# A change to a kernel

A Trainium2 kernel in raw Bass. Each change is traced through the code before it is run; then its result is given, and at the end why.

## The inputs

From the reference program:

~~~python
kernel_name = 'mk_seq_postln_d1_jaxref_r4_970e31'
~~~

The reference program's inputs, by name, type and shape:

~~~text
L0_attn_x: float32 [4, 1024, 256]
L0_attn_Wq: float32 [256, 16, 64]
L0_attn_bq: float32 [16, 64]
L0_attn_Wk: float32 [256, 16, 64]
L0_attn_bk: float32 [16, 64]
L0_attn_Wv: float32 [256, 16, 64]
L0_attn_bv: float32 [16, 64]
L0_attn_Wo: float32 [16, 64, 256]
L0_attn_bo: float32 [256]
L0_ffn_w_ln1: float32 [256]
L0_ffn_w_ln2: float32 [256]
L0_ffn_W_kvd: float32 [256, 64]
L0_ffn_W_qd: float32 [256, 64]
L0_ffn_W_ku: float32 [64, 128]
L0_ffn_W_qu: float32 [64, 128]
L0_ffn_W_vu: float32 [64, 256]
L0_ffn_W_ropeq: float32 [64, 128]
L0_ffn_W_ropek: float32 [256, 128]
L0_ffn_W_o: float32 [256, 256]
L0_ffn_Wg_s: float32 [256, 256]
L0_ffn_Wu_s: float32 [256, 256]
L0_ffn_Wd_s: float32 [256, 256]
L0_ffn_Wg_r: float32 [7, 256, 256]
L0_ffn_Wu_r: float32 [7, 256, 256]
L0_ffn_Wd_r: float32 [7, 256, 256]
L0_ffn_W_router: float32 [256, 7]
L0_ffn_routing_bias: float32 [7]
~~~

## The kernel

This version passes the check below. Parts that the changes do not touch are left out, as marked.

~~~python
from contextlib import ExitStack
import concourse.bass as bass
import concourse.mybir as mybir
import numpy as np
ALU = mybir.AluOpType
ACT = mybir.ActivationFunctionType
AX = mybir.AxisListType
F32 = mybir.dt.float32
# ... lines 9 to 14 stand in the diff
HALF = 512
NH = S // HALF
HEADS, HD = 16, 64
PAIRS = HEADS * HD // P
LN_EPS = 1e-5
Z_EPS = 1e-6
DMA = 16
def linear_attention(nc, x, Wq, bq, Wk, bk, Wv, bv, Wo, bo, x1):
    XW = D + 1
    STEPS = PAIRS + 3
    ring_x = []
    for s in range(STEPS):
        if s < PAIRS:
            ring_x.append(("kx", s))
        if s >= 3:
            ring_x.append(("m", s - 3))
    ring_x += [("out", t) for t in range(ST)]
    X_OF = {use: i for i, use in enumerate(ring_x)}
    XN = len(ring_x)
    XP = PAIRS
    TK = ST // 2
    KN = ST * NH
    AN = TK + KN
    assert XN % 2 == 0 and AN % 2 == 0 and XP % 2 == 0
    with ExitStack() as ctx:
        def sb(name, shape, dt=F32):
            return ctx.enter_context(nc.sbuf_tensor(name, shape, dt))
        def ps(name):
            return ctx.enter_context(nc.psum_tensor(name, [P, HALF], F32))
        def sem(name):
            return ctx.enter_context(nc.semaphore(name))
        wq_hi, wq_lo, wk_hi, wk_lo = (sb(n, [P, DC, HEADS * HD], F32R) for n in ("wq_hi", "wq_lo", "wk_hi", "wk_lo"))
        wv = sb("wv", [P, DC, HEADS * HD])
        wo = sb("wo", [P, PAIRS, D])
        ident = sb("ident1", [P, P])
        bq_c = sb("bq_c", [P, PAIRS])
        bq1_c = sb("bq1_c", [P, PAIRS])
        bv_c = sb("bv_c", [P, PAIRS])
        bk1 = sb("bk1", [P, HEADS * HD])
        bo_b = sb("bo_b", [P, D])
        neg1 = sb("neg1", [P, 1])
        bvwo = sb("bvwo", [P, PAIRS, D])
        xs = sb("xs", [P, ST, XW])
        xT_hi, xT_lo = sb("xT_hi", [P, DC, S], F32R), sb("xT_lo", [P, DC, S], F32R)
        qf = sb("qf", [P, PAIRS, S])
        kf = sb("kf", [P, ST, HEADS * HD])
        wq, wk = qf[:, 0:DC, :], kf[:, 0:DC, :]
        ke, ku = sb("ke", [P, 4, HALF]), sb("ku", [P, 4, HALF])
        qe, qu = ke, ku
        kx = sb("kx", [P, PAIRS, XW])
        kxT = sb("kxT", [P, 2, DC, P])
        kvT = sb("kvT", [P, 2, P])
        mm = kx[:, :, 0:D]
        ksb = sb("ksb", [P, PAIRS, 32])
        den = sb("den", [P, HALF // 2])
        z = sb("z", [P, HALF // 2])
        z_hi = sb("z_hi", [P, HALF // 2], F32R)
        zc = sb("zc", [P, HALF // 2], F32R)
        lo_rows = sb("lo_rows", [P, 1])
        pick = sb("pick", [P, PAIRS, 4, P], F32R)
        res = sb("res", [P, ST, D])
        h = res
        bvr = res[:, 0:4, :].rearrange("p s (a d) -> p (s a) d", d=P)
        bst = sb("bst", [P, ST, 6])
        mv = sb("mv", [P, ST, 2])
        ve, rstd, mhalf = sb("ve", [P, ST]), sb("rstd", [P, ST]), sb("mhalf", [P, ST])
        eps = sb("eps", [P, ST])
        psA = [ps(f"psA{i}") for i in range(2)]
        psQ = [ps(f"psQ{i}") for i in range(2)]
        psX = [ps(f"psX{i}") for i in range(2)]
        psT, psV = ps("psT"), ps("psV")
        k_in, q_in, o_in = sem("k_in"), sem("q_in"), sem("o_in")
# ... lines 87 to 89 left out
        const_ready, pick_step = sem("const_ready"), sem("pick_step")
# ... lines 91 to 134 left out
        def _(pool):
            pool.memset(ident[:], 0.0).then_inc(const_ready, 1)
# ... lines 137 to 144 left out
            pool.affine_select(out=ident[:], in_=ident[:], compare_op=ALU.not_equal, fill=1.0, base=0,
# ... lines 146 to 151 left out
            for part in range(2):
                for i in range(2):
                    cols = pick[:, :, :, HD * i:HD * i + HD]
                    pool.wait_ge(pick_step, 6 + 2 * part + i)
                    pool.affine_select(out=cols, in_=cols, compare_op=ALU.not_equal, fill=1.0, base=-(HEADS * part + i),
                                       pattern=[[-2, PAIRS], [-32, 4], [0, HD]], channel_multiplier=1).then_inc(pick_step, 1)
            pool.wait_ge(o_in, 4 * DMA)
            def batch(b, last):
                pool.wait_ge(r_in, b * DMA + DMA)
                pool.tensor_tensor(res[:], res[:], bo_b[:].unsqueeze(1).broadcast_to([P, ST, D]),
                                   ALU.add).then_inc(r_ready, 1)
                pool.wait_ge(mv_ready, b * ST + ST)
                pool.tensor_tensor(ve[:], mv[:, :, 1], eps[:], ALU.add).then_inc(rs_step, 1)
# ... lines 165 to 170 left out
        def _(act):
            act.sem_inc(q_free, 2)
            def k_exp(b):
                for n in range(KN):
                    act.wait_ge(a_used, b * AN + (TK + n + 1))
                    nc.scalar.activation(ke[:, n % 4, :], ku[:, n % 4, :], ACT.Exp, bias=neg1[:]).then_inc(e_ready, 1)
                    if isinstance(b, int) and b == 0 and n == KN // 2:
# ... lines 178 to 216 left out
        def _(dve):
            dve.sem_inc(qe_free, 4)
            def turned_x(b):
                for n in range(TK):
                    dve.wait_ge(a_ready, b * AN + (n + 1))
                    cols, src = slice(n * 256, (n + 1) * 256), psA[n % 2][:].rearrange("p (c t) -> p c t", c=DC)
# ... lines 223 to 227 left out
            dve.tensor_scalar(bk1[:], bk1[:], 1.0, None, ALU.add).then_inc(bias_ready, 1)
# ... lines 229 to 231 left out
            def other_weights():
                dve.wait_ge(w_hi_ready, 2)
                dve.tensor_tensor(wq_lo[:], wq, wq_hi[:], ALU.subtract).then_inc(w_lo_ready, 1)
                dve.tensor_scalar(bq1_c[:], bq_c[:], 1.0, None, ALU.add).then_inc(bias_ready, 1)
# ... lines 236 to 246 left out
            def k_features(b, z_of=None):
# ... lines 248 to 254 left out
                for n in range(KN):
# ... lines 256 to 259 left out
                    dve.tensor_tensor(ku[:, n % 4, :], psA[(TK + n) % 2][:], bk1[:, cols], ALU.add).then_inc(a_used, 1)
# ... lines 261 to 271 left out
            def batch(b, last):
# ... lines 273 to 277 left out
                for i, (what, p) in enumerate(ring_x[:2 * PAIRS]):
# ... lines 279 to 281 left out
                    else:
                        dve.scalar_tensor_tensor(mm[:, p, :], bvwo[:, p, :], kx[:, p, D:XW], psX[i % 2][:, 0:D],
                                                 ALU.mult, ALU.add).then_inc(x_used, 1)
# ... lines 285 to 288 left out
                dve.tensor_scalar(den[:], psV[:, 0:HALF // 2], Z_EPS, None, ALU.add).then_inc(z_step, 1)
# ... lines 290 to 294 left out
                dve.scalar_tensor_tensor(zc[:], z_hi[:].bitcast(F32), lo_rows[:], z[:], ALU.mult, ALU.add).then_inc(zc_ready, 1)
# ... lines 296 to 304 left out
                for t in range(ST + 2):
                    if t < ST:
                        i = X_OF[("out", t)]
                        dve.wait_ge(x_ready, b * XN + (XP + i + 1))
                        dve.tensor_tensor(h[:, t, :], psX[i % 2][:, 0:D], res[:, t, :], ALU.add).then_inc(x_used, 1)
# ... lines 310 to 328 left out
        def _(pe):
# ... lines 330 to 336 left out
            def turn_x(b, first, pairs=range(TK)):
                pe.wait_ge(x_in, b * DMA + DMA)
                for n in pairs:
                    if not (first and n < 2):
                        pe.wait_ge(a_used, b * AN + (n - 1))
                    for c in range(DC):
                        for j in range(2):
                            at = (c * 2 + j) * P
                            last = pe.transpose(psA[n % 2][:, at:at + P], xs[:, 2 * n + j, c * P:(c + 1) * P], ident[:])
# ... lines 346 to 356 left out
            def k_product(b, z_of=None):
                for n in range(KN):
# ... lines 359 to 361 left out
                    product(psA[(TK + n) % 2][:], lambda c: xT_hi[:, c, tok], lambda c: xT_lo[:, c, tok],
# ... lines 363 to 374 left out
            def batch(b, last_batch):
# ... lines 376 to 382 left out
                for s in range(STEPS):
# ... lines 384 to 390 left out
                    if 0 <= s - 1 < PAIRS:
# ... lines 392 to 395 left out
                        for c in range(DC):
                            last = pe.transpose(psT[:, c * P:(c + 1) * P], kx[:, p, c * P:(c + 1) * P], ident[:])
# ... lines 398 to 446 left out
QK_ROWS = 96
RMS_EPS = 1e-5
VW = 32
def latent_projections(nc, x1, w_ln1, W_kvd, W_qd, W_ku, W_qu, W_vu, W_ropeq, W_ropek, rope, qp, kp, v_dram):
# ... lines 451 to 454 left out
    with ExitStack() as ctx:
        def sb(name, shape, dt=F32):
            return ctx.enter_context(nc.sbuf_tensor("lp_" + name, shape, dt))
        def sem(name):
            return ctx.enter_context(nc.semaphore("lp_" + name))
        ident = sb("ident2", [P, P])
# ... lines 461 to 475 left out
        part = sb("part", [P, 4, 3, S], BF16)
# ... lines 477 to 481 left out
        const_ready, w_ready = sem("const2_ready"), sem("w2_ready")
# ... lines 483 to 488 left out
        def _(sp):
# ... lines 490 to 507 left out
            def batch(b, last):
                def store(j):
# ... lines 510 to 512 left out
                    for i in range(3):
                        sp.dma_start(dst[b, i, rows, :], part[:, j, i, :]).then_inc(part_out[j], DMA)
# ... lines 515 to 531 left out
        def _(pool):
            pool.memset(w_v[:], 0.0).then_inc(const_ready, 1)
            pool.memset(w_up[:], 0.0).then_inc(const_ready, 1)
            pool.memset(ident[:], 0.0).then_inc(const_ready, 1)
# ... lines 536 to 541 left out
            pool.affine_select(out=ident[:], in_=ident[:], compare_op=ALU.not_equal, fill=1.0, base=0,
                               pattern=[[-1, P]], channel_multiplier=1).then_inc(const_ready, 1)
            def norm(b):
# ... lines 545 to 549 left out
                pool.tensor_tensor(rms[:], rms[:], eps[:], ALU.add).then_inc(rms_step, 1)
            def batch(b, last):
                for j in range(4):
# ... lines 553 to 555 left out
                    pool.tensor_tensor(part[:, j, 2, :], r1[:, j, :], part[:, j, 1, :], ALU.subtract).then_inc(l_ready, 1)
# ... lines 557 to 561 left out
        def _(act):
# ... lines 563 to 574 left out
            def high(b, j, src):
                act.wait_ge(part_out[j], b * PARTS + 1)
                nc.scalar.copy(part[:, j, 0, :], src).then_inc(h_ready, 1)
# ... lines 578 to 602 left out
        def _(dve):
# ... lines 604 to 618 left out
            def normalise(b):
# ... lines 620 to 622 left out
                if not (isinstance(b, int) and b == 0):
# ... lines 624 to 627 left out
            def rotate(b, i, use):
# ... lines 629 to 635 left out
                dve.tensor_tensor(rot[:, i, :], t1[:], t2[:], ALU.add).then_inc(rot_ready, 1)
            def split(b, j, src, rel):
                dve.wait_ge(h_ready, b * 4 + (j + 1))
                dve.wait_ge(part_out[j], b * PARTS + 1)
                dve.tensor_tensor(r1[:, j, :], src, part[:, j, 0, :], ALU.subtract).then_inc(rel, 1)
            def middle(b, j):
                dve.tensor_copy(part[:, j, 1, :], r1[:, j, :]).then_inc(m_ready, 1)
# ... lines 643 to 649 left out
                middle(b, KR)
                if not last:
                    normalise(b + 1)
                split(b, Q, ring[NOPEQ % 3][:], dve_rel)
                dve.wait_ge(dve_rel, b * 4 + 4)
                middle(b, Q)
                rotate(b, 1, ROPEQ)
                split(b, QR, rot[:, 1, :], r1_ready)
                dve.wait_ge(r1_ready, b * 2 + 2)
                middle(b, QR)
            with dve.Fori(0, B - 1) as b:
                batch(b, False)
            batch(B - 1, True)
        @block.tensor
        def _(pe):
            pe.wait_ge(const_ready, 9)
            def transposes(b, first):
                pe.wait_ge(xn_ready, b * ST + ST)
                for i in range(2):
                    if not first:
                        if i == 0:
                            pe.wait_ge(act_rel, (b - 1) * 5 + 5)
                        else:
                            pe.wait_ge(dve_rel, (b - 1) * 4 + 4)
                    for c in range(DC):
                        for s in range(4):
                            at = c * HALF + s * P
                            last = pe.transpose(ring[(TR0 + i) % 3][:, at:at + P], xn[:, 4 * i + s, c * P:(c + 1) * P], ident[:])
                    last.then_inc(pe_done, 1)
            transposes(0, True)
            pe.wait_ge(w_ready, 7)
            def project(use, pairs):
                for h in range(NH):
                    cols = slice(h * HALF, (h + 1) * HALF)
                    for i, (w, src) in enumerate(pairs):
                        last = pe.matmul(ring[3 if use == LATENT else use % 3][:, cols], w, src[:, cols], start=i == 0, stop=i == len(pairs) - 1)
                last.then_inc(pe_done, 1)
            def batch(b, last_batch):
                pe.wait_ge(act_rel, b * 5 + 2)
                project(LATENT, [(w_lat[:, c, :], xT[:, c, :]) for c in range(DC)])
                project(ROPEK, [(w_rk[:, c, :], xT[:, c, :]) for c in range(DC)])
                pe.wait_ge(act_rel, b * 5 + 3)
                project(NOPEK, [(w_up[:, 0, :], lat[:])])
                for i in range(2):
                    if i == 0:
                        pe.wait_ge(dve_rel, b * 4 + 1)
                    if i == 1:
                        pe.wait_ge(dve_rel, b * 4 + 2)
                    for s in range(4):
                        at = (4 * i + s) * P
                        last = pe.matmul(ring[(VAL0 + i) % 3][:, s * D:(s + 1) * D], lat[:, at:at + P], w_v[:],
                                         start=s % 2 == 0, stop=s % 2 == 1, skip_group_check=True)
                    last.then_inc(pe_done, 1)
                pe.wait_ge(dve_rel, b * 4 + 3)
                project(NOPEQ, [(w_up[:, 1, :], lat[:])])
                pe.wait_ge(act_rel, b * 5 + 4)
                project(ROPEQ, [(w_up[:, 2, :], lat[:])])
                if not last_batch:
                    transposes(b + 1, False)
            with pe.Fori(0, B - 1) as b:
                batch(b, False)
            batch(B - 1, True)
def rope_table():
    inv = (1.0 / np.float32(10000.0) ** (np.arange(0, ROPE_W, 2, dtype=np.float32) / np.float32(ROPE_W))).astype(np.float32)
    angle = np.arange(S, dtype=np.float32)[None, :] * np.concatenate([inv, inv])[:, None]
    sign = np.where(np.arange(ROPE_W) < ROPE_W // 2, -1, 1).astype(np.float32)[:, None]
    return np.stack([np.cos(angle), np.sin(angle) * sign]).astype(np.float32)
GH = 4
NG = MH // GH
HI, MID, LO = range(3)
ROWS = QK_ROWS + 3
# ... lines 721 to 726 stand in the diff
    LOAD = 7 * DMA
    def at(b, g, per, n):
        return b * (NG * per) + (g * per + n)
    with ExitStack() as ctx:
        def sb(name, shape, dt=F32):
            return ctx.enter_context(nc.sbuf_tensor("sm_" + name, shape, dt))
        def sem(name):
            return ctx.enter_context(nc.semaphore("sm_" + name))
        qs = [sb(f"qs{i}", [ROWS, GH, S], BF16) for i in range(NG)]
        ks = [sb(f"ks{i}", [ROWS, GH, S], BF16) for i in range(NG)]
# ... lines 737 to 743 stand in the diff
        mx = [sb(f"mx{i}", [P, 2, ST, GH]) for i in range(2)]
        neg = [sb(f"neg{i}", [P, GH * ST]) for i in range(2)]
        rem = [sb(f"rem{i}", [P, GH * ST]) for i in range(2)]
        nb = [sb(f"nb{i}", [P, 3, GH * ST], BF16) for i in range(2)]
        mt = [sb(f"mt{i}", [QK_ROWS, P], BF16) for i in range(2)]
        yb = [sb(f"yb{i}", [P, HALF]) for i in range(2)]
        psA = [ctx.enter_context(nc.psum_tensor(f"sm_psMax{i}", [P, 2, HALF], F32)) for i in range(2)]
        psB = [ctx.enter_context(nc.psum_tensor(f"sm_psS{i}", [P, HALF], F32)) for i in range(3)]
        psO = ctx.enter_context(nc.psum_tensor("psO", [P, HALF], F32))
        psM = psA[0]
        load_in = [sem(f"load_in{i}") for i in range(NG)]
        m_in = sem("m_in")
        clear_ready, cleared = sem("clear_ready"), sem("cleared")
        y_out = [sem(f"y_out{i}") for i in range(2)]
        const_ready, ones_ready = sem("const3_ready"), sem("ones_ready")
        max_ready, max_used = sem("max_ready"), sem("max_used")
        mx_ready, neg_step = sem("mx_ready"), sem("neg_step")
        mt_ready, mt_copied = sem("mt_ready"), sem("mt_copied")
        s_ready, e_ready = sem("s_ready"), sem("exp_ready")
        y_turn = sem("y_turn")
        pv_done, y_copied = sem("pv_done"), sem("y_copied")
        block = ctx.enter_context(nc.Block())
        @block.sync
        def _(sp):
            for i in range(2):
                sp.sem_inc(y_out[i], 1)
            def load(b, g):
                b, g = (b, g) if g < NG else (b + 1, g - NG)
                def rows(src, part, n, same):
                    f = src[b, part].rearrange("(d h) t -> d h t", h=MH)[:, GH * g:GH * g + GH, :]
                    if n == 1:
                        return f.rearrange("d h t -> d (h t)")
                    if same:
                        return f.rearrange("d h t -> d (h t)").unsqueeze(0).broadcast_to([n, MHD, GH * S])
                    return src[b, part:part + n].rearrange("c (d h) t -> c d h t", h=MH)[:, :, GH * g:GH * g + GH, :]\
                        .rearrange("c d h t -> c d (h t)")
                for dst, src, same in ((qs[g], qp, True), (ks[g], kp, False)):
                    for lo, n, part in ((0, 3, HI), (48, 2, MID if same else HI), (80, 1, LO if same else HI)):
                        sp.dma_start(dst[lo:lo + 16 * n].rearrange("p h t -> p (h t)"),
                                     rows(src, part, n, same)).then_inc(load_in[g], DMA)
                sp.dma_start(vp[g][:], v_dram[b].rearrange("(i t) c -> t i c", t=P)[
                    :, :, g * GH * VW:(g + 1) * GH * VW]).then_inc(load_in[g], DMA)
            def store_maxima(b, g):
                sp.wait_ge(mt_copied, at(b, g, 1, 2))
                dst, src = qs[(g + 1) % NG], mt[(g + 1) % 2]
                for part in range(3):
                    sp.dma_start(dst[QK_ROWS + part:QK_ROWS + part + 1].rearrange("p h (i t) -> p (h i) t", t=P),
                                 src[part * 32:(part + 1) * 32, :]).then_inc(m_in, DMA)
            def store_y(b, g, qh):
                sp.wait_ge(y_copied, at(b, g, 2, qh + 1))
                sp.sem_inc(y_turn, 1)
                sp.dma_start(y_dram[b, qh, g], yb[qh][:]).then_inc(y_out[qh], DMA)
            for g in range(3):
                load(0, g)
            store_maxima(0, -1)
            def group(b, g, last):
                if not (last and g == NG - 1):
                    sp.wait_ge(pv_done, at(b, g, SN, 3))
                if not (last and g > 0):
                    load(b, g + 3)
                store_y(b, g, 0)
                if not (last and g == NG - 1):
                    store_maxima(b, g)
                store_y(b, g, 1)
            with sp.Fori(0, B - 1) as b:
                for g in range(NG):
                    group(b, g, False)
            sp.wait_ge(clear_ready, 1)
            for rows in slots:
                n_rows = rows.shape[0] // P
                sp.dma_start(rows.rearrange("(n p) d -> p n d", p=P),
                             clear[:].unsqueeze(1).broadcast_to([P, n_rows, D])).then_inc(cleared, DMA)
            for g in range(NG):
                group(B - 1, g, True)
            for i in range(2):
                sp.wait_ge(y_out[i], B * NG * DMA + 1)
            sp.wait_ge(cleared, len(slots) * DMA)
        @block.gpsimd
        def _(pool):
            pool.memset(clear[:], 0.0).then_inc(clear_ready, 1)
            pool.memset(zero[:], 0.0).then_inc(const_ready, 1)
            pool.memset(ident[:], 0.0).then_inc(const_ready, 1)
            pool.memset(mask[:], 0.0).then_inc(const_ready, 1)
            pool.memset(mask_t[:], 0.0).then_inc(const_ready, 1)
# ... lines 828 to 834 stand in the diff
            pool.wait_ge(const_ready, 7)
            for i in range(NG):
                pool.memset(ks[i][QK_ROWS:ROWS], 1.0).then_inc(ones_ready, 1)
                pool.wait_ge(ones_ready, i + 1)
            def negate(b, g, par):
                def done(n):
                    return at(b, g, 5, n)
                pool.wait_ge(mx_ready, at(b, g, 1, 1))
                pool.tensor_tensor(neg[par][:].rearrange("p (j i) -> p j i", j=GH), zero[:].rearrange("p (j i) -> p j i", j=GH),
                                   mx[par][:, 0].rearrange("p i j -> p j i"), ALU.subtract).then_inc(neg_step, 1)
                pool.wait_ge(neg_step, done(1))
                pool.tensor_tensor(nb[par][:, HI], neg[par][:], zero[:], ALU.add).then_inc(neg_step, 1)
                pool.wait_ge(neg_step, done(2))
                pool.tensor_tensor(rem[par][:], neg[par][:], nb[par][:, HI], ALU.subtract).then_inc(neg_step, 1)
                pool.wait_ge(neg_step, done(3))
                pool.tensor_tensor(nb[par][:, MID], rem[par][:], zero[:], ALU.add).then_inc(neg_step, 1)
                pool.wait_ge(neg_step, done(4))
                pool.tensor_tensor(nb[par][:, LO], rem[par][:], nb[par][:, MID], ALU.subtract).then_inc(neg_step, 1)
            negate(0, 0, 0)
            def group(b, g, last):
                if not (last and g == NG - 1):
                    negate(b, g + 1, (g + 1) % 2)
            with pool.Fori(0, B - 1) as b:
                for g in range(NG):
                    group(b, g, False)
            for g in range(NG):
                group(B - 1, g, True)
        @block.vector
        def _(dve):
            dve.sem_inc(max_used, 2)
            def unit(b, g, u):
                g, par = g, g % 2
                i, jj, part = Y_UNITS[u]
                if u == 0 and not (isinstance(b, int) and b == 0 and g < 2):
# ... lines 869 to 876 stand in the diff
                                      ALU.max).then_inc(mx_ready, 1)
            for u in range(UN):
                unit(0, 0, u)
            for u in range(UN // 2):
                unit(0, 1, u)
            def group(b, g, last):
                for k in range(SN):
                    ahead, us = (1, (12 + 2 * k, 13 + 2 * k)) if k < 6 else (2, (2 * k - 12, 2 * k - 11))
                    if not (last and g + ahead >= NG):
                        for u in us:
                            unit(b, g + ahead, u)
            with dve.Fori(0, B - 1) as b:
                for g in range(NG):
                    group(b, g, False)
            for g in range(NG):
                group(B - 1, g, True)
        @block.scalar
        def _(act):
            act.sem_inc(e_ready, 3)
            def copy_maxima(b, g):
                par = (g + 1) % 2
                act.wait_ge(mt_ready, at(b, g, 1, 2))
                nc.scalar.copy(mt[par][:], psM[0:QK_ROWS, 0, 0:P]).then_inc(mt_copied, 1)
            def copy_y(b, g, qh):
                act.wait_ge(pv_done, at(b, g, SN, (SN if qh else 4) + 3))
                act.wait_ge(y_out[qh], at(b, g, DMA, 1))
                nc.scalar.copy(yb[qh][:], psO[:]).then_inc(y_copied, 1)
            copy_maxima(0, -1)
            def group(b, g, first, last):
                for k, (qh, i) in enumerate(Y_STEPS):
                    q0 = max(HALF * qh, P * i)
                    n = HALF * (qh + 1) - q0
                    if k == 9 and not (last and g == NG - 1):
                        copy_maxima(b, g)
                    for j in range(GH):
                        act.wait_ge(s_ready, at(b, g, EN, k * GH + j + 1))
                        if j == 0:
                            act.wait_ge(pv_done, at(b, g, SN, k + 1))
                        nc.scalar.activation(pt[k % 3][:, j, 0:n], psB[(k * GH + j) % 3][:, 0:n], ACT.Exp).then_inc(e_ready, 1)
                        if j == 1 and k == 1 and not (first and g == 0):
                            copy_y(b, g - 1, 1)
                        if j == 1 and k == 5:
                            copy_y(b, g, 0)
            for g in range(NG):
                group(0, g, True, False)
            with act.Fori(1, B - 1) as b:
                for g in range(NG):
                    group(b, g, False, False)
            for g in range(NG):
                group(B - 1, g, False, True)
            copy_y(B - 1, NG - 1, 1)
        @block.tensor
        def _(pe):
            pe.sem_inc(pv_done, 3)
            pe.wait_ge(const_ready, 7)
            def unit(b, g, u):
                i, jj, part = Y_UNITS[u]
                if u == 0:
                    over = g // NG
                    pe.wait_ge(load_in[g % NG], (b + over) * LOAD + LOAD)
                diagonal = part == i // 4
                w = P * (i + 1) - HALF * part if diagonal else HALF
                q, kk = qs[g % NG], ks[g % NG]
                pe.wait_ge(max_used, at(b, g, UN, u + 1))
                if u == 6 and not (isinstance(b, int) and b == 0 and g == 0):
                    pe.wait_ge(mt_copied, at(b, g - 2, 1, 2))
# ... lines 943 to 951 stand in the diff
                pe.wait_ge(neg_step, at(b, g, 5, 10))
                if not (isinstance(b, int) and b == 0 and g == -1):
                    pe.wait_ge(mt_copied, at(b, g, 1, 1))
                if g < 0:
                    pe.wait_ge(max_used, at(b, 1, UN, 7))
                elif last and g + 2 >= NG:
                    pe.wait_ge(max_used, at(b, NG - 1, UN, UN + 1))
                else:
                    pe.wait_ge(max_used, at(b, g + 2, UN, 7))
                pe.matmul(psM[0:QK_ROWS, 0, 0:P], nb[par][:].rearrange("p c n -> p (c n)"), ident[:],
                          start=True, stop=True).then_inc(mt_ready, 1)
            for u in range(UN):
                unit(0, 0, u)
            for u in range(UN // 2):
                if u == 6:
                    transpose_maxima(0, -1)
                unit(0, 1, u)
            pe.wait_ge(ones_ready, NG)
            def weighted_sum(b, g, k):
                qh, i = Y_STEPS[k]
                q0 = max(HALF * qh, P * i)
                n = HALF * (qh + 1) - q0
                pe.wait_ge(e_ready, at(b, g, EN, (k + 1) * GH + 3))
                if i == 0 and not (isinstance(b, int) and b == 0 and g == 0 and qh == 0):
                    pe.wait_ge(y_copied, at(b, g, 2, qh))
                for j in range(GH):
                    last = pe.matmul(psO[VW * j:VW * (j + 1), q0 - HALF * qh:HALF], vp[g % NG][:, i, VW * j:VW * (j + 1)],
                                     pt[k % 3][:, j, 0:n], start=i == 0, stop=i == 4 * qh + 3)
                last.then_inc(pv_done, 1)
            def group(b, g, first, last):
                for k, (qh, i) in enumerate(Y_STEPS):
                    q0 = max(HALF * qh, P * i)
                    n = HALF * (qh + 1) - q0
                    if k == 0:
                        pe.wait_ge(m_in, at(b, g, 3 * DMA, 3 * DMA))
                    ahead, us = (1, (12 + 2 * k, 13 + 2 * k)) if k < 6 else (2, (2 * k - 12, 2 * k - 11))
                    for j in range(GH):
                        pe.wait_ge(e_ready, at(b, g, EN, k * GH + j + 1))
                        diagonal = i // 4 == qh
                        done = pe.matmul(psB[(k * GH + j) % 3][:, 0:n], ks[g][:, j, i * P:(i + 1) * P], qs[g][:, j, q0:q0 + n],
                                         start=True, stop=not diagonal)
                        if diagonal:
                            done = pe.matmul(psB[(k * GH + j) % 3][:, 0:P], ident[:], mask_t[:], start=False, stop=True)
                        done.then_inc(s_ready, 1)
                        if j % 2 == 1 and not (last and g + ahead >= NG):
                            unit(b, g + ahead, us[j // 2])
                    if k == 9 - 1 and not (last and g == NG - 1):
                        transpose_maxima(b, g, last)
                    if k >= 1:
                        weighted_sum(b, g, k - 1)
                    elif not (first and g == 0):
                        weighted_sum(b if g > 0 else b - 1, g - 1 if g > 0 else NG - 1, SN - 1)
            for g in range(NG):
                group(0, g, True, False)
            with pe.Fori(1, B - 1) as b:
                for g in range(NG):
                    group(b, g, False, False)
            for g in range(NG):
                group(B - 1, g, False, True)
            weighted_sum(B - 1, NG - 1, SN - 1)
NBLK = B * NH
TT = HALF // P
NCOL = NBLK * TT
ER = 7
NE = ER + 1
TOPK = 2
WGT, WUP, WDN = range(3)
GROUP_COLS = ((0, 16), (16, NCOL))
GROUP_TILES = tuple(TOPK * (hi - lo) + ER - 1 for lo, hi in GROUP_COLS)
GROUP_FIRST = (0, GROUP_TILES[0])
# ... lines 1022 to 1028 stand in the diff
        def sb(name, shape, dt=F32):
            return ctx.enter_context(nc.sbuf_tensor("rt_" + name, shape, dt))
        def ps(name):
            return ctx.enter_context(nc.psum_tensor("rt_" + name, [P, HALF], F32))
        def sem(name):
            return ctx.enter_context(nc.semaphore("rt_" + name))
        ident = sb("ident4", [P, P])
        wo = sb("wo4", [P, DC, D])
        wr = sb("wr", [P, DC, ER])
        wr2 = sb("wr2", [P, DC, ER])
        ln2 = sb("ln2", [P, DC])
        rb = sb("rb", [P, ER])
        rank = sb("rank", [P, NCOL, ER])
        half, inv_d, eps = sb("half4", [P, TT]), sb("inv_d4", [P, TT]), sb("eps4", [P, TT])
        tri, ones = sb("tri", [P, P], BF16), sb("ones4", [P, P], BF16)
        below = sb("below", [P, ER, ER])
        yT = sb("yT", [P, NG, HALF])
        x1b = sb("x1b", [P, TT, D])
        rden = sb("rden", [P, TT, MH])
        yn = sb("yn", [P, TT, D])
        ynT = sb("ynT", [P, DC, HALF])
        x2s = sb("x2s", [P, TT, D])
        ssq, rms, rn = sb("ssq4", [P, TT]), sb("rms4", [P, TT]), sb("rn4", [P, TT])
        xnT = sb("xnT4", [P, DC, HALF])
        w_raw = sb("w_raw", [P, 2, 3, DC, D])
        logit = sb("logit", [P, NCOL, ER])
        late = yn[:].rearrange("p s d -> p (s d)")
        prob, tie, hot1, hot2 = (late[:, i * NCOL * ER:(i + 1) * NCOL * ER].rearrange("p (s e) -> p s e", e=ER) for i in range(4))
        top1, top2, pick, total = (sb(n, [P, NCOL]) for n in ("top1", "top2", "pick", "total"))
        both = sb("both", [P, NCOL, ER], BF16)
        count = sb("count", [P, NG2, ER], BF16)
        n_tiles, base, ends, base_slot = (sb(n, [P, NG2, ER]) for n in ("n_tiles", "base", "ends", "base_slot"))
        after = ynT[:].rearrange("p c t -> p (c t)")
        lower = after[:, 640:640 + NG2 * ER * ER].rearrange("p (g e f) -> p g e f", g=NG2, e=ER)
        slot = after[:, 768:768 + TOPK * NCOL].rearrange("p (k s) -> p k s", k=TOPK)
        past = after[0:1, 0:NTILE * ER].rearrange("p (j e) -> p j e", e=ER)
        tile_f = after[0:1, 896:896 + NTILE]
        psY, psT, psW = ([ps(f"{n}{i}") for i in range(2)] for n in ("psY", "psT4", "psW"))
        psL = ps("psL")
        w_in, y_in, x1_in = sem("w4_in"), sem("y_in"), sem("x1b_in")
        const_ready = sem("const4_ready")
        y_ready, y_used, t_ready, t_used = sem("yT_ready"), sem("yT_used"), sem("t4_ready"), sem("t4_used")
        den_ready = sem("den_ready")
        o_ready, x2_ready, sq_ready = sem("o4_ready"), sem("x2_ready"), sem("sq4_ready")
        rms_step, rn_ready, xn_ready = sem("rms4_step"), sem("rn4_ready"), sem("xn4_ready")
        sum_ready = sem("sum_ready")
        raw_in = [sem(f"raw_in{i}") for i in range(2)]
        wr_ready, raw_scaled, w_hi_ready, w_lo_ready = (sem(n) for n in ("wr_ready", "raw_scaled", "w4_hi_ready", "w4_lo_ready"))
        l_ready, l_used, chain = sem("l4_ready"), sem("l4_used"), sem("router_step")
        p_ready, turn = sem("prob_ready"), sem("turn4")
        rank_ready, map_ready = sem("rank_ready"), sem("map_ready")
        block = ctx.enter_context(nc.Block())
        def rows(t_dram, t):
            return t_dram.rearrange("b (h s p) d -> (b h) p s d", h=NH, p=P)[t]
        @block.sync
        def _(sp):
            def load_w(e):
                i = e % 2
                if e >= 2:
                    sp.wait_ge(w_lo_ready, 2 * (e - 1))
                for j, (w_s, w_r) in enumerate(((Wg_s, Wg_r), (Wu_s, Wu_r), (Wd_s, Wd_r))):
                    w = w_s if e == 0 else w_r[e - 1]
                    sp.dma_start(w_raw[:, i, j], w.rearrange("(c p) n -> p c n", p=P)).then_inc(raw_in[i], DMA)
            def load_y(t):
                sp.wait_ge(y_ready, t * TT)
                sp.dma_start(yT[:], y_dram.rearrange("b h g p t -> (b h) p g t")[t]).then_inc(y_in, DMA)
            sp.dma_start(yT[:], y_dram.rearrange("b h g p t -> (b h) p g t")[0]).then_inc(y_in, DMA)
            sp.dma_start(x1b[:], rows(x1, 0)).then_inc(x1_in, DMA)
            sp.dma_start(wo[:], W_o.rearrange("(c p) n -> p c n", p=P)).then_inc(w_in, DMA)
            sp.dma_start(wr[:], W_router.rearrange("(c p) n -> p c n", p=P)).then_inc(w_in, DMA)
            sp.dma_start(ln2[:], w_ln2.rearrange("(c p) -> p c", p=P), allow_slow_non_contiguous=True).then_inc(w_in, DMA)
            sp.dma_start(rb[:], routing_bias.partition_broadcast(P)).then_inc(w_in, DMA)
# ... lines 1101 to 1112 left out
        def _(pool):
            pool.memset(ident[:], 0.0).then_inc(const_ready, 1)
# ... lines 1115 to 1123 left out
            pool.affine_select(out=ident[:], in_=ident[:], compare_op=ALU.not_equal, fill=1.0, base=0,
                               pattern=[[-1, P]], channel_multiplier=1).then_inc(const_ready, 1)
            pool.affine_select(out=tri[:], in_=tri[:], compare_op=ALU.is_gt, fill=0.0, base=0,
                               pattern=[[1, P]], channel_multiplier=-1).then_inc(const_ready, 1)
            pool.affine_select(out=below[:], in_=below[:], compare_op=ALU.is_gt, fill=0.0, base=0,
# ... lines 1129 to 1140 left out
            for t in range(NBLK):
# ... lines 1142 to 1146 left out
                pool.tensor_tensor(rms[:], rms[:], eps[:], ALU.add).then_inc(rms_step, 1)
                split(t)
        @block.scalar
        def _(act):
            def first(t, seen):
                for i in range(2):
                    act.wait_ge(t_ready, seen + (i + 1))
# ... lines 1154 to 1158 left out
            def second(t, seen):
                if t >= 1:
                    act.wait_ge(l_ready, t)
                for i in range(2):
                    act.wait_ge(t_ready, seen + (i + 1))
# ... lines 1164 to 1183 left out
        def _(dve):
# ... lines 1185 to 1196 left out
            def second(t):
                dve.wait_ge(x1_in, t * DMA + DMA)
                for s in range(TT):
                    dve.wait_ge(o_ready, t * 2 + (s // 2 + 1))
                    dve.tensor_tensor(x2s[:, s, :], psW[s // 2][:, (s % 2) * D:(s % 2 + 1) * D], x1b[:, s, :],
                                      ALU.add).then_inc(x2_ready, 1)
            def sum_x(t):
                dve.wait_ge(x2_ready, t * TT + TT)
                dve.tensor_tensor(acc[:, t * TT:(t + 1) * TT, :], x2s[:], x1b[:], ALU.add).then_inc(sum_ready, 1)
# ... lines 1206 to 1211 left out
            def logits(t):
                dve.wait_ge(l_ready, t + 1)
                dve.tensor_tensor(logit[:, t * TT:(t + 1) * TT, :], psL[:, 0:8 * TT].rearrange("p (s e) -> p s e", e=8)[:, :, 0:ER],
                                  rb[:].unsqueeze(1).broadcast_to([P, TT, ER]), ALU.add).then_inc(l_used, 1)
# ... lines 1216 to 1233 left out
            for top, hot in ((top1, hot1), (top2, hot2)):
                then(dve.tensor_reduce(top[:], prob, AX.X, ALU.max))
                then(dve.tensor_tensor(tie, prob, wide(top), ALU.is_equal))
                then(dve.tensor_tensor(tie, tie, rank[:], ALU.mult))
                then(dve.tensor_reduce(pick[:], tie, AX.X, ALU.max))
                then(dve.tensor_tensor(hot, tie, wide(pick), ALU.is_equal))
                if hot is hot1:
                    then(dve.scalar_tensor_tensor(prob, hot, -2.0, prob, ALU.mult, ALU.add))
            then(dve.tensor_tensor(both[:], hot1, hot2, ALU.add))
            for g, (lo, hi) in enumerate(GROUP_COLS):
                then(dve.tensor_reduce(n_tiles[:, g, :], both[:, lo:hi, :].rearrange("p s e -> p e s"), AX.X, ALU.add))
            dve.tensor_copy(count[:], n_tiles[:]).then_inc(map_ready, 1)
            dve.tensor_tensor(total[:], top1[:], top2[:], ALU.add).then_inc(map_ready, 1)
# ... lines 1247 to 1253 left out
            then(dve.tensor_scalar(n_tiles[:], counts, 1.0 / P, 63.5 / P, ALU.mult, ALU.add))
            then(dve.tensor_scalar(n_tiles[:], n_tiles[:], ROUND, -ROUND, ALU.add, ALU.add))
            then(dve.tensor_tensor(lower, n_tiles[:].unsqueeze(2).broadcast_to([P, NG2, ER, ER]),
                                   below[:].unsqueeze(1).broadcast_to([P, NG2, ER, ER]), ALU.mult))
            then(dve.tensor_reduce(base[:], lower, AX.X, ALU.add))
            then(dve.tensor_scalar(base_slot[:], base[:], float(P), None, ALU.mult))
            for g, (lo, hi) in enumerate(GROUP_COLS):
                then(dve.tensor_tensor(tie[:, lo:hi, :], psW[0][:, lo * ER:hi * ER].rearrange("p (s e) -> p s e", e=ER),
                                       base_slot[:, g, :].unsqueeze(1).broadcast_to([P, hi - lo, ER]), ALU.add))
            then(dve.tensor_tensor(hot1, hot1, tie, ALU.mult))
            then(dve.tensor_reduce(slot[:, 0, :], hot1, AX.X, ALU.add))
            then(dve.tensor_tensor(hot2, hot2, tie, ALU.mult))
            then(dve.tensor_reduce(slot[:, 1, :], hot2, AX.X, ALU.add))
            then(dve.tensor_copy(idx[:], slot))
            then(dve.tensor_tensor(ends[:], base[:], n_tiles[:], ALU.add))
# ... lines 1269 to 1272 left out
            then(dve.tensor_reduce(tile_f, past, AX.X, ALU.add))
            then(dve.tensor_scalar(tile_e[:], tile_f, float(ER - 1), None, ALU.min))
        @block.tensor
        def _(pe):
            pe.wait_ge(const_ready, 10 + ER)
            def turn(dst, src):
                for c in range(DC):
                    for a in range(2):
                        at = c * 256 + a * P
                        last = pe.transpose(dst[:, at:at + P], src[:, a, c * P:(c + 1) * P], ident[:])
                last.then_inc(t_ready, 1)
            def outputs(t):
                pe.wait_ge(y_in, t * DMA + DMA)
                for s in range(TT):
                    if t >= 1 or s >= 2:
                        pe.wait_ge(y_used, t * TT + (s - 1))
                    for g in range(NG):
                        last = pe.transpose(psY[s % 2][:, g * P:(g + 1) * P], yT[:, g, s * P:(s + 1) * P], ident[:])
# ... lines 1291 to 1345 left out
def experts(nc, slots, y_slots, wgu_hi, wgu_lo, wd, xn_all, acc, sw, idx, tile_e, out):
# ... lines 1347 to 1353 left out
    with ExitStack() as ctx:
        def sb(name, shape, dt=F32):
            return ctx.enter_context(nc.sbuf_tensor("ex_" + name, shape, dt))
        def ps(name):
            return ctx.enter_context(nc.psum_tensor("ex_" + name, [P, HALF], F32))
        def sem(name):
            return ctx.enter_context(nc.semaphore("ex_" + name))
        ident = sb("ident", [P, P])
# ... lines 1362 to 1380 left out
        const_ready = sem("const_ready")
# ... lines 1382 to 1421 left out
        def _(pool):
            pool.memset(ident[:], 0.0).then_inc(const_ready, 1)
# ... lines 1424 to 1427 left out
            pool.affine_select(out=ident[:], in_=ident[:], compare_op=ALU.not_equal, fill=1.0, base=0,
# ... lines 1429 to 1447 left out
            def rsqrt(t):
                pool.wait_ge(mv_ready, t * TT + TT)
                cols = slice(t * TT, (t + 1) * TT)
                pool.tensor_tensor(ve[:, cols], mv[:, cols, 1], eps[:], ALU.add).then_inc(rs_step, 1)
# ... lines 1452 to 1505 left out
        def _(dve):
# ... lines 1507 to 1523 left out
            def shared_low(n, s):
                dve.wait_ge(d_ready, n + 1)
                dve.tensor_tensor(acc[:, s, :], psD[n % 2][:, D:HALF], acc[:, s, :], ALU.add).then_inc(acc_half, 1)
            def shared_high(n, s):
                dve.wait_ge(acc_half, s + 1)
                dve.tensor_tensor(acc[:, s, :], psD[n % 2][:, 0:D], acc[:, s, :], ALU.add).then_inc(d_used, 1)
            def rows_out(n):
# ... lines 1531 to 1534 left out
                dve.tensor_tensor(y[:, j % YRING, :], psD[n % 2][:, 0:D], dl[:, n % 2, :], ALU.add).then_inc(d_used, 1)
            def mix(s, k):
# ... lines 1537 to 1542 left out
                dve.scalar_tensor_tensor(acc[:, s, :], yg[:, i % GRING, :], sw[:, k, s:s + 1], acc[:, s, :],
                                         ALU.mult, ALU.add).then_inc(mixed if k else mix_half, 1)
# ... lines 1545 to 1580 left out
        def _(pe):
            pe.wait_ge(const_ready, 5)
            picked = {}
            def turn_x(n):
# ... lines 1585 to 1592 left out
                for c in range(DC):
                    last = pe.transpose(psX[n % 2][:, c * P:(c + 1) * P], src[:, c * P:(c + 1) * P], ident[:])
# ... lines 1595 to 1614 left out
            def turn_h(n):
# ... lines 1616 to 1618 left out
                for c in range(DC):
                    last = pe.transpose(psH[n % 2][:, c * P:(c + 1) * P], h[:, n % 2, c * P:(c + 1) * P], ident[:])
# ... lines 1621 to 1644 left out
def layer(nc, out, rope, x, Wq, bq, Wk, bk, Wv, bv, Wo, bo, w_ln1, w_ln2, W_kvd, W_qd, W_ku, W_qu, W_vu,
# ... lines 1646 to 1656 left out
    with ExitStack() as ctx:
        def sb(name, shape, dt=F32):
            return ctx.enter_context(nc.sbuf_tensor(name, shape, dt))
        wgu_hi, wgu_lo = (sb(f"gate_up_{part}", [P, NE, DC, 2, D], F32R) for part in ("hi", "lo"))
        wd = sb("down_parts", [P, NE, DC, 2, D], F32R)
        xn_all, acc = sb("x2_norm", [P, NCOL, D]), sb("sums", [P, NCOL, D])
        sw, idx = sb("shares", [P, TOPK, NCOL]), sb("slot_of", [P, TOPK, NCOL], U32)
        tile_e = sb("tile_expert", [1, NTILE], I32)
# ... lines 1665 to 1687 left out
~~~

## The check

Each version is built for the chip and then run in the instruction-level simulator with its race detector on. The run must end, and the outputs must be finite and agree with the reference within bounds. A version can fail by a data race, a semaphore race, a deadlock, NaN or inf, wrong values, a read of memory that it has not written, or a refusal by the build. The simulator fills memory that was never written with NaN and refuses most reads of bytes that still belong to an earlier tile.

## Change 1, to the kernel above

~~~diff
--- before.py
+++ after.py
@@ -9,6 +9,7 @@
 BF16 = mybir.dt.bfloat16
 F32R = mybir.dt.float32r
 P = 128
+U32, I32 = mybir.dt.uint32, mybir.dt.int32
 B, S, D = 4, 1024, 256
 DC = D // P
 ST = S // P
@@ -721,6 +722,7 @@
 NEG = -3.0e38
 Y_UNITS = [(i, jj, part) for i in range(ST) for part in range(i // 4 + 1) for jj in range(GH // 2)]
 Y_STEPS = [(0, i) for i in range(4)] + [(1, i) for i in range(ST)]
+LOWEST = -3.0e38
 def softmax_attention(nc, qp, kp, v_dram, y_dram, slots):
     UN, SN = len(Y_UNITS), len(Y_STEPS)
     EN = SN * GH
@@ -737,7 +739,9 @@
         vp = [sb(f"vp{i}", [P, ST, GH * VW]) for i in range(NG)]
         pt = [sb(f"pt{i}", [P, GH, HALF]) for i in range(3)]
         ident = sb("ident3", [P, P], BF16)
-        mask = sb("mask", [P, P], BF16)
+        mask = sb("mask", [P, HALF])
+        masked = sb("masked", [P, 2, HALF])
+        seen = sb("seen", [P, 1])
         mask_t = sb("mask_t", [P, P], BF16)
         zero = sb("zero", [P, GH * ST])
         clear = sb("clear", [P, D])
@@ -828,7 +832,7 @@
             pool.wait_ge(const_ready, 4)
             pool.affine_select(out=ident[:], in_=ident[:], compare_op=ALU.not_equal, fill=1.0, base=0,
                                pattern=[[-1, P]], channel_multiplier=1).then_inc(const_ready, 1)
-            pool.affine_select(out=mask[:], in_=mask[:], compare_op=ALU.is_ge, fill=NEG, base=0,
+            pool.affine_select(out=mask[:, HALF - P:], in_=mask[:, HALF - P:], compare_op=ALU.is_ge, fill=NEG, base=0,
                                pattern=[[-1, P]], channel_multiplier=1).then_inc(const_ready, 1)
             pool.affine_select(out=mask_t[:], in_=mask_t[:], compare_op=ALU.is_ge, fill=NEG, base=0,
                                pattern=[[1, P]], channel_multiplier=-1).then_inc(const_ready, 1)
@@ -869,8 +873,17 @@
                     dve.wait_ge(neg_step, at(b, g - 2, 5, 1))
                 w = P * (i + 1) - HALF * part if part == i // 4 else HALF
                 dve.wait_ge(max_ready, at(b, g, UN, u + 1))
-                dve.tensor_reduce(mx[par][:, part, i, 2 * jj:2 * jj + 2], psA[u % 2][:, :, 0:w],
-                                  AX.X, ALU.max).then_inc(max_used, 1)
+                if part == i // 4:
+                    if u == 0 and g == 0 and isinstance(b, int) and b == 0:
+                        dve.wait_ge(const_ready, 7)
+                    dve.tensor_copy(seen[:], psA[u % 2][:, 0, 0:1])
+                    for a in range(2):
+                        last = dve.tensor_tensor_reduce(masked[:, a, 0:w], psA[u % 2][:, a, 0:w], mask[:, HALF - w:HALF], 1.0, LOWEST,
+                                                        ALU.add, ALU.max, mx[par][:, part, i, 2 * jj + a:2 * jj + a + 1])
+                    last.then_inc(max_used, 1)
+                else:
+                    dve.tensor_reduce(mx[par][:, part, i, 2 * jj:2 * jj + 2], psA[u % 2][:, :, 0:w],
+                                      AX.X, ALU.max).then_inc(max_used, 1)
                 if u == UN - 1:
                     dve.wait_ge(max_used, at(b, g, UN, UN + 2))
                     dve.tensor_tensor(mx[par][:, 0, 4:ST], mx[par][:, 0, 4:ST], mx[par][:, 1, 4:ST],
@@ -943,9 +956,7 @@
                 for a in range(2):
                     j = 2 * jj + a
                     last = pe.matmul(psA[u % 2][:, a, 0:w], q[0:QK_ROWS, j, i * P:(i + 1) * P],
-                                     kk[0:QK_ROWS, j, part * HALF:part * HALF + w], start=True, stop=not diagonal)
-                    if diagonal:
-                        last = pe.matmul(psA[u % 2][:, a, w - P:w], ident[:], mask[:], start=False, stop=True)
+                                     kk[0:QK_ROWS, j, part * HALF:part * HALF + w], start=True, stop=True)
                 last.then_inc(max_ready, 1)
             def transpose_maxima(b, g, last=False):
                 par = (g + 1) % 2
@@ -1022,7 +1033,6 @@
 NG2 = len(GROUP_COLS)
 NTILE = sum(GROUP_TILES)
 ROUND = float(1 << 23)
-U32, I32 = mybir.dt.uint32, mybir.dt.int32
 def output_and_router(nc, y_dram, x1, W_o, w_ln2, W_router, routing_bias,
                       Wg_s, Wu_s, Wd_s, Wg_r, Wu_r, Wd_r, wgu_hi, wgu_lo, wd, xn_all, acc, sw, idx, tile_e):
     with ExitStack() as ctx:
~~~

### Trace

1. The diff, hunk by hunk.
 - Hunk 1: `U32, I32` are defined near the top of the file.
 - Hunk 2: `LOWEST = -3.0e38` is added.
 - Hunk 3: `mask` goes from `[P, P]` BF16 to `[P, HALF]` F32. `masked` `[P, 2, HALF]` and `seen` `[P, 1]` are new.
 - Hunk 4: the select for `mask` works on its last 128 columns.
 - Hunk 5: the vector unit takes diagonal blocks through `tensor_copy` into `seen` and two `tensor_tensor_reduce`. These touch `psA`, `mask`, `masked`, `mx`, `max_used` and `const_ready`.
 - Hunk 6: the tensor unit drops the mask matmul into `psA` and uses `stop=True`.
 - Hunk 7: the later `U32, I32` line goes.

2. Names. `U32` is used in `layer` (`slot_of`) and `I32` in `tile_expert`. Both are module globals, now set earlier, to the same types. `LOWEST` is defined before `softmax_attention`. The names bind.

3. Geometry. Slot reuse gives NG: `load(b, g + 3)` follows the wait that ends group g-1, so NG = 4. `Y_UNITS` has 4·1·2 + 4·2·2 = 24 entries, so UN = 24. `Y_STEPS` has 12.

4. Space. `mask` grows from 256 to 2048 bytes, `masked` adds 4096, and `seen` is 4 bytes before padding. Other softmax buffers: `qs` 32768, `ks` 32768, `vp` 16384, `pt` 24576, `yb` 4096, `clear` 1024, and the small ones under 3 KiB. The sum is near 120 KiB against about 208 KiB usable. The expert weights in `layer` alone take 96 KiB. Whether they are live beside this function sits in left-out lines, so a total over both cannot be formed. PSUM is unchanged: 4 banks for `psA`, 3 for `psB`, 1 for `psO`.

5. Is the mask aligned? For a diagonal block, w = P·(i+1) - HALF·part. Unit 0 has i=0 and w=128, so `mask[:, HALF - w:HALF]` is columns 384..511, exactly the selected ones. For i=2, w=384, the slice is 128..511: 256 zero columns, then the triangle. For i=7, part=1, w=512, the whole tile is read. The old matmul put the triangle at `w - P:w`, the same place. The select keeps the value where p - col >= 0, as before. Columns 0..383 are written by `pool.memset(mask[:], 0.0)`. No byte of `mask` is read unwritten.

6. Is the mask ready when the vector engine reads it? `const_ready` rises by four memsets, then three selects, to 7. The new wait is `dve.wait_ge(const_ready, 7)` in unit (0,0,0). That unit has part 0 == 0//4, so the branch is taken and b is the integer 0. Later diagonal units follow on the same queue. Pool does not wait on the vector engine before reaching 7, so no cycle forms.

7. Values. `tensor_tensor_reduce` adds the mask slice to the scores, scales by 1.0, and takes the max with start `LOWEST`. A masked element is about -3e38 plus a score. With fp32 spacing there near 2e31 it stays finite. The diagonal element has mask 0, so every row has at least one true score and `LOWEST` never wins. Results match the old masked maximum. They land at `2 * jj + a`, where the old reduce wrote the pair `2 * jj:2 * jj + 2`.

8. Operands. in0 is PSUM F32 and in1 is SBUF F32, so one PSUM input, within the rule of the Trainium skill's PSUM page that a VectorE instruction takes at most one tensor from PSUM. Output and accumulator are SBUF F32. Free sizes agree at w. All operands start at partition 0, so the two-quadrant hang condition does not arise. The builder's own checks on `tensor_tensor_reduce` are not printed, and its accumulator argument order looks consistent: out, in0, in1, scale, start, op0, op1, accumulator.

9. PSUM group. Each a has its own bank in `psA[u % 2]`. One matmul with start and stop true writes w columns, and the reads cover 0:w only. Nothing stale is read. `diagonal` still feeds w. `last` is the a=1 matmul and carries `max_ready`.

10. Does `psA` get overwritten too early? PE unit u waits `max_used` u+1. With the initial 2, this means units 0..u-2 are complete. Vector unit u-2 now reads with three instructions and only the last increments. The Trainium skill's PSUM page says the VectorE queue is strict FIFO. So the increment of the a=1 reduce follows the `seen` read and the a=0 read. The count stays one per unit: the else branch increments once, the diagonal branch once. `UN + 2` and `UN + 1` stay correct, as does the `transpose_maxima` wait of `UN, 7`.

11. Is `mx` complete before it is combined? At u = 23 the vector engine waits `max_used` at 24 + 2, which unit 23's own a=1 reduce supplies. The a=0 accumulator write is an earlier write of the same engine. The combine reads rows 4..7: part 0 from the plain reduce, part 1 from the diagonal path. Rows 0..3 come from part 0, diagonal. Pool reads after `mx_ready`. The RAW hazard that the skill warns of (a statistic read stale by the next op) is covered by this wait.

12. Reuse of `masked` and `seen`. Units 0 and 1 (jj 0 and 1) are both diagonal. Unit 1 waits only for `max_ready` 2, and PE unit 1 does not need vector unit 0, so no semaphore orders unit 0's write of `masked[:, 0]` against unit 1's. Is that a race? Both are writes of one engine, nothing reads either buffer, and the queue is strict FIFO with a drain between ops. The skill's warning about the missing fence concerns a read after a write. It does not say that write after write is unsafe. With a=1 and the `seen` copy between, the two writes of `masked[:, 0]` are three instructions apart. The order closes by FIFO, but whether the race detector grants it is not shown; this stays the main risk.

13. Reuse of `mx[par]` by group g+2. The wait on `neg_step` at u=0 precedes the new branch, and pool's first negate step has by then read `mx`. Unit 0 writes only after that wait. In the loop over b the same wait applies, since only b=0, g<2 skip it.

14. Removed block: PE no longer reads `mask`. Its `wait_ge(const_ready, 7)` stays for `ident` and `mask_t`. Matmul count is not counted by any semaphore, since only `last` increments.

15. Weighing. Masks, values, counts and initialisation all close. The riskiest new accesses are the repeated unsemaphored writes of `masked` and `seen`, closed by the vector engine's in-order queue with `last.then_inc(max_used, 1)` behind them. If this fails, a data race report is likeliest, then a build refusal of the new instruction. The forecast is a pass.

Verdict before the run: it passes the check (chance of passing: 66 in 100).

### Result

The version failed with a data race.

~~~text
RaceCondition: Single-core race (core 0)
WRITE(sm_seen) without proper synchronization with prior op WRITE(sm_seen) which is DVE instruction #618, but this WRITE is only synchronized with DVE instructions through #617.
Prior Instruction I-3722 : DVE TensorCopy wait:S[sm_const3_ready]>=7 out=[dt.float32@sm_seen_set:[[1, 128], [1, 1]]] in=[dt.float32@sm_psMax0_set:[[1024, 128], [1, 1]]] 
Current Instruction I-3726 : DVE TensorCopy wait:S[sm_max_ready]>=2 out=[dt.float32@sm_seen_set:[[1, 128], [1, 1]]] in=[dt.float32@sm_psMax1_set:[[1024, 128], [1, 1]]] 
~~~

## Trying a fix

Step 12 found this fault: writes #618 (I-3722) and I-3726 to `sm_seen` belong to units 0 and 1, and `max_ready` 2 vouches only through #617. `masked` has the same slip. Waiting for the previous unit's `max_used` count orders both without more space.

~~~diff
--- before.py
+++ after.py
@@ -877,4 +877,5 @@
                     if u == 0 and g == 0 and isinstance(b, int) and b == 0:
                         dve.wait_ge(const_ready, 7)
+                    dve.wait_ge(max_used, at(b, g, UN, u + 2))
                     dve.tensor_copy(seen[:], psA[u % 2][:, 0, 0:1])
                     for a in range(2):
~~~

The initial 2 plus one increment per earlier unit gives exactly `u + 2` within a group, so the wait needs only work already queued and cannot deadlock. It covers `seen` and both halves of `masked`, across groups too, because units run in increasing order. All later `max_used` increments follow on the vector queue. No space is added. The remaining risk is a hidden fault in the accumulator writes or values of the new reduces. Chance of passing: 85 in 100.

The patched version passed the check.

The run confirms that ordering each diagonal unit behind the previous unit's `max_used` increment clears the report in the simulator; it was not run on a chip. The patch cures both `seen` and `masked`, which were not tested apart. From i = 4 on, the first diagonal unit follows a plain reduce that touches neither buffer, and PE's own wait on `max_used` already covers the last diagonal unit before it, so there the wait orders more than needed.

## Why change 1 failed

The deciding rule comes from the message: the detector does not take DVE queue order as ordering two writes of the same bytes. Before the change each `tensor_reduce` wrote its own columns of `mx[par]`, with no scratch shared by neighbouring units.

In the printed code nothing reads `seen` or `masked`, so whichever write lands last alters no result: the reported race alone harms nothing on a chip, and the patch satisfies the checker without changing a result.

The trace in hindsight. Step 12 went wrong. It reached the exact place, noting that "no semaphore orders unit 0's write of `masked[:, 0]` against unit 1's", then wrote "The order closes by FIFO" and admitted that the detector's view was not shown. The check includes the race detector, so queue order could not close the step.

The printed code gave a warning: `dve.wait_ge(max_used, at(b, g, UN, UN + 2))` before the combine, and pool's `neg_step` waits, order dependent work on a single engine by semaphore. The patched version puts a wait of the same kind before the `seen` copy. The count was also at hand: two initial increments release PE for units 0 and 1, so unit 1 carries no news of unit 0's vector work.

Step 3's inference of NG from `load(b, g + 3)` does not prove 4. Step 15 repeated the false closure of step 12, though it did rank a data race as the likeliest failure.

To carry over. When a change adds a single scratch or throwaway output that the vector engine writes again, find for each rewrite a semaphore wait, direct or through another engine, or an explicit drain, that covers the previous write, even when both are on the same DVE queue. Initial credits such as `sem_inc(max_used, 2)` cover none of the writes made after them.
